# A change to a kernel

A Trainium2 kernel in raw Bass. Each change is traced through the code before it is run; then its result is given, and at the end why.

## The inputs

From the reference program:

~~~python
kernel_name = 'mk_gnn_resnorm_d2_gnn_r32_6052f0'
~~~

The reference program's inputs, by name, type and shape:

~~~text
x: float32 [3125, 128]
src: int32 [103125]
dst: int32 [103125]
edge_attr_20: float32 [103125, 20]
edge_weight: float32 [103125]
L0_gnn_W_in: float32 [128, 128]
L0_gnn_b_in: float32 [128]
L0_gnn_Wf1: float32 [20, 128]
L0_gnn_bf1: float32 [128]
L0_gnn_Wf2: float32 [128, 128]
L0_gnn_bf2: float32 [128]
L0_gnn_Wo1: float32 [128, 128]
L0_gnn_bo1: float32 [128]
L0_gnn_Wo2: float32 [128, 128]
L0_gnn_bo2: float32 [128]
L1_gnn_W1_w: float32 [128, 128]
L1_gnn_W1_b: float32 [128]
L1_gnn_W2_w: float32 [128, 128]
L1_gnn_W2_b: float32 [128]
L1_gnn_Watt_w: float32 [128, 128]
L1_gnn_Watt_b: float32 [128]
L1_gnn_a: float32 [256, 1]
~~~

## The kernel

This version passes the check below. Parts that the changes do not touch are left out, as marked.

~~~python
import math
from contextlib import ExitStack
import concourse.bass as bass
from concourse import mybir
F32 = mybir.dt.float32
BF16 = mybir.dt.bfloat16
I32 = mybir.dt.int32
I16 = mybir.dt.int16
U8 = mybir.dt.uint8
ALU = mybir.AluOpType
ACT = mybir.ActivationFunctionType
AX = mybir.AxisListType.X
P = 128
N, D = 3125, 128
NB = -(-N // P)
NP = NB * P
CB = 5
NC = NB // CB
CN = CB * P
Q = 126
QN = NB * Q
CQ = CB * Q
# ... lines 23 to 29 left out
TQ = HALF // P
TG = WG // P
PAD_DST = 4095
MR = D + 2
W = 6
KT = 3
NK = QN // W
# ... lines 37 to 43 left out
YARD = 17536
# ... lines 45 to 49 left out
HG = 5
HB = NB // HG
WN = 42
NWIN = -(-NP // WN)
RW = D + 1
# ... lines 55 to 70 left out
XR = 4
# ... lines 72 to 84 left out
CR = 4
EARLY = 2
TWICE = 8
def build(nc, a, out):
    ctx = ExitStack()
    with ctx:
        def sb(name, shape, dt=F32):
            return ctx.enter_context(nc.sbuf_tensor(name, shape, dt))
        def sem(name):
            return ctx.enter_context(nc.semaphore(name))
# ... lines 95 to 110 left out
        ps_d = ctx.enter_context(nc.psum_tensor("ps_d", [P, 2, 512], F32))
# ... lines 112 to 130 left out
        w1x = sb("w1x", [P, MR])
# ... lines 132 to 139 left out
        b1x = sb("b1x", [1, MR])
# ... lines 141 to 143 left out
        cf_left = sb("cf_left", [1, D])
        cf_split = sb("cf_split", [1, 3, TQ, D], BF16)
        cf3 = sb("cf3", [P, TQ * D], BF16)
        wa2b = sb("wa2b", [P, P])
        agg_t = sb("agg_t", [P, NP])
        last_bases = sb("last_bases", [1, NB], I32)
        last_away = sb("last_away", [P, NB, KS[NS - 1] + 1])
        added = sems("added", XR)
        def scattered(r, halves):
            return 16 * sum(min(TQ, REAL - k * TQ) for k in range(r, halves, XR))
        def all_added(eng, halves):
            for r in range(XR):
                eng.wait_ge(added[r], scattered(r, halves))
        yard = sb("yard", [P, YARD])
        LK = KS[NS - 1]
        LATE_TILES = NB * LK + CB
        LATE_AT = [w * LK + max(0, w - (NB - CB)) for w in range(NB + 1)]
        LATE_K = [KF[NS - 1][w] for w in range(NB)]
        CHUNK_K = [LATE_K[c * CB] for c in range(NC)]
# ... lines 163 to 168 stand in the diff
            return eng.dma_start(late[:, LATE_AT[w]:LATE_AT[w] + LATE_K[w], :],
                                 table[NS - 1][bass.ds(base, LATE_K[w] * P), :].rearrange("(k p) d -> p k d", p=P)
                                 ).then_inc(late_in[w // CB], 16)
        edges = ctx.enter_context(ExitStack())
        def held(name, shape, dt=F32):
            return edges.enter_context(nc.sbuf_tensor(name, shape, dt))
        win_i = held("win_i", [P, NWIN], I32)
        win_off = held("win_off", [P, NWIN])
        src_col = held("src_col", [P, NT], I32)
        lo_f = held("lo_f", [P, NT])
        pos = held("pos", [P, NT], I32)
        bases = held("bases", [1, NS * NB], I32)
        bases_f = held("bases_f", [1, NS * NB])
        tot_row = held("tot_row", [1, NS * NB])
        tot_all = held("tot_all", [P, NS * NB])
        rounds = held("rounds", [1, 1], I32)
        passes = held("passes", [1, 1], I32)
        slot = held("slot", [P, NS, KM])
        away = held("away", [P, NS, NB, KM])
# ... lines 188 to 200 left out
        def window(first, w):
            start = nc.s_assert_within((first + w * WN) * 3, 0, (NP - WN) * 3, skip_runtime_bounds_check_because=(
                "base_row is at most NP - WN * (number of windows)"))
            return bass.ds(start, 3 * WN)
        def off_slots():
            for s in range(NS):
                k = KS[s] + 1
                ins = nc.vector.tensor_tensor(away[:, s, :, 0:k], slot[:, s, 0:k].unsqueeze(1).to_broadcast([P, NB, k]),
                                              tot_all[:, s * NB:(s + 1) * NB].unsqueeze(2).to_broadcast([P, NB, k]),
# ... lines 210 to 222 left out
        def plots(first):
            at = [first]
            def plot(shape, dt=F32, size=4):
                rows, count = shape[0], math.prod(shape[1:])
                words = -(-count * size // 4)
                flat = yard[0:rows, at[0]:at[0] + words]
                at[0] += words
                assert at[0] <= YARD
                if dt is not F32:
                    flat = flat.bitcast(dt)[:, 0:count]
                if len(shape) == 2:
                    return flat
                names = "abc"[0:len(shape) - 1]
                return flat.rearrange(f"p ({' '.join(names)}) -> p {' '.join(names)}",
                                      **{n: k for n, k in zip(names, shape[1:])})
            return plot, at
        plot, after = plots(0)
        win1 = plot([P, NB, NT], BF16, 2)
        tri_bf = plot([P, P], BF16, 2)
        sel = plot([R2, NB], BF16, 2)
        first_2 = plot([R2, NT], BF16, 2)
        early, _ = plots(after[0])
        dst_in_rows = early([NG, WG], I32)
        own = plot([P, NB, P])
        lo_i = plot([P, NT], I32)
        share = plot([1, NS * NB])
        slot_i = plot([P, KM], I32)
        round_i = plot([1, RMAX], I32)
        round_n = plot([1, RMAX])
        share_top = plot([1, 1])
# ... lines 253 to 258 stand in the diff
        blk_key = plot([P, NK])
        tid = plot([P, SC])
        iota_two = plot([P, (P + KW) // 2])
        iota_lo = iota_two.bitcast(BF16)[:, 0:P]
        iota_key = iota_two.bitcast(BF16)[:, P:P + KW]
        tile_of = plot([P, NK, KT], I16, 2)
        shared = after[0]
        plot, after = plots(shared)
        dst7 = plot([P, SC, P], I32)
        src7 = plot([P, SC, P], I32)
        work_i = plot([P, 3, SC * P], I32).rearrange("p u (c n) -> p u c n", c=SC)
        dst7_f = plot([P, SC, P])
        sixth = plot([P, SC, P])
        block6 = plot([P, SC, P])
        in6 = plot([P, SC, P])
        high = plot([P, SC])
        low = plot([P, SC])
        high_col = plot([P, SC])
        low_col = plot([P, SC])
        blk_first = plot([P, NK])
# ... lines 279 to 285 left out
        plot, _ = plots(shared)
        under = plot([P, 2 * SC, NK], BF16, 2).rearrange("p (u c) n -> p u c n", u=2)
        plot, _ = plots(shared + 5 * SC * P)
# ... lines 289 to 292 left out
        plot, after = plots(shared)
        key2 = plot([P, NPAIR, 2], BF16, 2)
        lo2 = plot([P, NPAIR, 2], BF16, 2)
        paired = after[0]
        pick = plot([P, SC, NPAIR], BF16, 2)
        plot, _ = plots(paired)
# ... lines 299 to 331 left out
        def own_product(b, k, bank):
# ... lines 333 to 336 left out
            for w in range(w0, w0 + nw):
                mm = nc.tensor.matmul(bank[:, (w - w0) * n:(w - w0 + 1) * n], sel[:, w:w + 1].to_broadcast([R2, P]), first_2[:, t0:t0 + n],
# ... lines 339 to 351 left out
        with ExitStack() as prep:
            def tmp(name, shape, dt=F32):
                return prep.enter_context(nc.sbuf_tensor(name, shape, dt))
# ... lines 355 to 373 left out
            RK_PREP = 17
# ... lines 375 to 378 left out
            x_in = sem("x_in")
# ... lines 380 to 397 left out
            rk = sem("rk")
# ... lines 399 to 409 left out
            def _(sp):
                sp.dma_start(w_in[:], a["L0_gnn_W_in"]).then_inc(x_in, 16)
                sp.dma_start(b_in_b[:], a["L0_gnn_b_in"].partition_broadcast(P)).then_inc(x_in, 16)
                sp.dma_start(x_t[:], a["x_t"]).then_inc(x_in, 16)
# ... lines 414 to 446 left out
                firsts = [value(sp, ctrl[0:1, i:i + 1], NP - WN) for i in range(2)]
                sp.wait_ge(wrote, 16 * (NS + NC - 1))
                sp.wait_ge(h_end_out, 16)
                for i in range(2):
                    sp.dma_start(h_win[:, i, :], h_rows[window(firsts[i], 0), :]).then_inc(win_in[i], 16)
# ... lines 452 to 461 left out
            def _(act):
# ... lines 463 to 471 left out
                def split_cf(k):
                    act.wait_ge(small, 14 + k)
                    left = (cf_row, cf_left, cf_left)[k]
                    nc.scalar.activation(cf_split[:, k, :, :], left[:].unsqueeze(1).to_broadcast([1, TQ, D]),
                                         ACT.Copy).then_inc(cf_ready, 1)
                def high_h(c):
                    act.wait_ge(h_here, c + 1)
                    nc.scalar.activation(h3(c)[:, :, 0:D], h_sum[:, c % 2, :, :],
                                         ACT.Copy).then_inc(h_hi, 1)
                def middle_h(c):
                    act.wait_ge(h_rest, c + 1)
                    nc.scalar.activation(h3(c)[:, :, D:2 * D], h_left[:, c % 2, :, :],
                                         ACT.Copy).then_inc(h_mid, 1)
                nc.scalar.preload_act_table_set("natural_log_exp_and_others")
                act.wait_ge(small, 1)
                nc.scalar.activation(agg_t[:], ones[:, 0:1].to_broadcast([P, NP]), ACT.Copy, scale=0.0).then_inc(agg_zero, 1)
# ... lines 488 to 502 left out
            def _(pool):
# ... lines 504 to 534 left out
                pool.wait_ge(rk, 3)
# ... lines 536 to 541 left out
            def _(pe):
# ... lines 543 to 554 left out
                pe.wait_ge(rk, 3)
# ... lines 556 to 567 left out
                pe.wait_ge(x_in, 48)
                h_chunk(0)
                pe.wait_ge(rk, 4)
# ... lines 571 to 577 left out
                pe.wait_ge(rk, 6)
# ... lines 579 to 596 left out
                pe.wait_ge(rk, 7)
# ... lines 598 to 607 left out
                pe.wait_ge(rk, 11)
# ... lines 609 to 612 left out
                pe.wait_ge(rk, 12)
# ... lines 614 to 616 left out
            def _(dve):
# ... lines 618 to 623 left out
                def rank_link(ins):
                    ranked[0] += 1
                    ins.then_inc(rk, 1)
                    dve.wait_ge(rk, ranked[0])
                def rows_h(c):
# ... lines 629 to 632 left out
                    nc.vector.tensor_tensor(h_sum[:, c % 2, :, :], h_bank(c).rearrange("p (b d) -> p b d", d=D),
                                            b_in_b[:].unsqueeze(1).to_broadcast([P, CB, D]), ALU.add).then_inc(h_here, 1)
# ... lines 635 to 684 left out
                assert done[0] == 4
# ... lines 686 to 697 left out
                assert ranked[0] == 4
# ... lines 699 to 711 left out
                assert done[0] == 12
# ... lines 713 to 721 left out
                assert ranked[0] == 6
# ... lines 723 to 726 left out
                assert done[0] == 13
# ... lines 728 to 730 left out
                assert ranked[0] == 7
                first_sums(0, RB[1])
                first_parts(0, RB[1])
                assert ranked[0] == 11
# ... lines 735 to 738 left out
                assert done[0] == 14
                nc.vector.tensor_copy(w1x[:, MR - 1:MR], s[:, 256:257])
                nc.vector.tensor_copy(b1x[:, D:D + 1], ones_row[:, 0:1])
                nc.vector.tensor_copy(b1x[:, MR - 1:MR], s[0:1, 260:261])
# ... lines 743 to 749 left out
                assert done[0] == 16
# ... lines 751 to 753 left out
                assert done[0] == 17
# ... lines 755 to 760 left out
                assert ranked[0] == 12
# ... lines 762 to 768 left out
                assert ranked[0] == RK_PREP
        steps = ctx.enter_context(ExitStack())
        ended = sem("ended")
        with ExitStack() as conv:
            def tmp(name, shape, dt=F32):
                return conv.enter_context(nc.sbuf_tensor(name, shape, dt))
# ... lines 775 to 777 left out
            x_rows = tmp("x_rows", [P, XR, TQ, RW])
# ... lines 779 to 790 left out
            assert P + NK + SC + KW + MAXP <= QT_LATE * P
# ... lines 792 to 880 left out
            def acc(first, count=1):
                return ps_d[:, 0, first * P:(first + count) * P]
# ... lines 883 to 889 left out
            RK_ALL = RK_PREP + 8
# ... lines 891 to 910 left out
            def cells(j, first):
                return stage[:, j, :, first:first + GB * W].rearrange("p h (b d) -> p b h d", d=W)
# ... lines 913 to 931 left out
            def keys(b):
                t0, t1 = BANKS[b]
                n = t1 - t0
                return nc.vector.tensor_tensor(
                    key2[:, t0 * TP:t1 * TP, :].rearrange("p (b k) u -> p b k u", k=KT),
                    ps_d[:, 0, 0:n * TP].rearrange("p (b k) -> p b k", k=KT).unsqueeze(3).to_broadcast(
                        [P, n * NKT, KT, 2]),
                    blk_key[:, t0 * NKT:t1 * NKT].unsqueeze(2).unsqueeze(3).to_broadcast([P, n * NKT, KT, 2]),
                    ALU.subtract)
            def los(b):
                t0, t1 = BANKS[b]
                n = (t1 - t0) * TP
                return nc.scalar.activation(lo2[:, t0 * TP:t1 * TP, :],
                                            ps_d[:, 1, 0:n].unsqueeze(2).to_broadcast([P, n, 2]), ACT.Copy)
            def one_hots(buf, pair, lo_numbers, key_numbers):
                at = pair if isinstance(pair, slice) else bass.ds(pair, GP)
                nc.vector.tensor_tensor(
                    oh_lo[:, buf, :, :].rearrange("p g (n u) -> p g n u", u=2),
                    lo2[:, at, :].unsqueeze(2).to_broadcast([P, GP, P // 2, 2]),
                    lo_numbers.rearrange("p (n u) -> p n u", u=2).unsqueeze(1).to_broadcast([P, GP, P // 2, 2]),
                    ALU.is_equal)
                return nc.vector.tensor_tensor(
                    oh_key[:, buf, :, :].rearrange("p g (n u) -> p g n u", u=2),
                    key2[:, at, :].unsqueeze(2).to_broadcast([P, GP, KW // 2, 2]),
                    key_numbers.rearrange("p (n u) -> p n u", u=2).unsqueeze(1).to_broadcast([P, GP, KW // 2, 2]),
# ... lines 957 to 973 left out
            def _(sp):
                n_win = value(sp, ctrl[0:1, NG:NG + 1], NWIN, 1)
                def load_window(i):
                    first = value(sp, ctrl[0:1, i:i + 1], NP - WN)
                    sp.dma_start(h_win[:, i % 2, :], h_rows[window(first, 0), :]).then_inc(win_in[i % 2], 16)
# ... lines 979 to 1019 left out
                def more_windows():
# ... lines 1021 to 1027 left out
                    with sp.Fori(0, NG) as i:
# ... lines 1029 to 1033 left out
                        first = value(sp, ctrl[0:1, bass.ds(i, 1)], NP - WN)
                        with sp.Fori(0, n_win) as w:
                            sp.wait_ge(win_used, i * n_win + w + 1)
                            sp.dma_start(h_win[:, 0, :], h_rows[window(first, w), :]).then_inc(g_win, 16)
# ... lines 1038 to 1044 left out
                def more_rounds(count, first):
                    with sp.Fori(0, count) as r:
                        sp.wait_ge(m_set, r * 2 + 2)
                        stand_alone(sp)
                        whole_round(r * (NS * NB) + first)
                with sp.If(n_win < 2):
                    one_window(range(MID // 2))
                with sp.If(n_win > 1):
# ... lines 1053 to 1055 left out
                    sp.wait_ge(rk, RK_ALL)
# ... lines 1057 to 1060 left out
                with sp.If(n_win < 2):
                    sp.wait_ge(rk, RK_ALL)
                    n_round = value(sp, rounds[0:1, 0:1], RMAX + 1, 1)
                    one_window(range(MID // 2, NG))
                    rest_of_window()
                    with sp.If(n_round > 1):
                        sp.wait_ge(back_out, len(SETS))
                        all_added(sp, NH)
                        more_rounds(n_round - 1, 0)
                for j in range(2):
                    sp.wait_ge(c_out[j], (NB + 1 - j) // 2 * 32)
                with sp.If(n_pass > 1):
                    with sp.Fori(1, n_pass) as k:
                        sp.wait_ge(l_key, k * len(BANKS))
                        stand_alone(sp)
                        with sp.Fori(0, NB) as t:
                            at = k * NB + t
                            sp.dma_start(stage[:, 0:1, :, :], c_tab[bass.ds(t, 1)].rearrange("a p h n -> p a h n")).then_inc(l_in, 16)
                            sp.wait_ge(l_add, at * TGR + (1 - NB) * TGR)
                            sp.dma_start(c_tab[bass.ds(t, 1)].rearrange("a p h n -> p a h n"),
                                         stage[:, 0:1, :, :]).then_inc(l_out, 16)
                            sp.wait_ge(l_mask, at + 1 - NB)
                            sp.dma_start(m_tab[bass.ds(t, 1)].rearrange("a p h n -> p a h n"),
# ... lines 1084 to 1095 stand in the diff
                def hidden(j, rows):
                    return nc.tensor.matmul(ps_v[:, j, :], wf1[:], rows, start=True, stop=True)
                def bias(j):
                    nc.tensor.matmul(ps_wh[:, j, 0, :], ones3[:], cf3[:], start=True, stop=False, skip_group_check=True)
                def gather(j, bank, rows, first_window):
                    for q in range(TQ):
                        mm = nc.tensor.matmul(ps_wh[:, bank, 1, q * D:(q + 1) * D], onehot_t[:, j, q * P:(q + 1) * P],
                                              rows, start=first_window and q == 0, stop=False,
                                              skip_group_check=True)
                    return mm
                def second(j):
                    for q in range(TQ):
                        mm = nc.tensor.matmul(ps_wh[:, j, 0, q * D:(q + 1) * D], filt[:, j, q * P:(q + 1) * P], wf2[:],
                                              start=False, stop=True, skip_group_check=True)
                    return mm
                def first_layer(k):
                    i, j = k // 2, k % 2
                    pe.wait_ge(f_in[i % 2], (i // 2 + 1) * 16)
                    pe.wait_ge(filt_done, k - 1)
# ... lines 1115 to 1239 left out
                def more_rounds(count, first):
                    with pe.Fori(0, count) as r:
                        whole_round(r * (NS * NB) + first)
                with pe.If(n_win < 2):
                    one_window(range(MID))
                with pe.If(n_win > 1):
                    more_windows()
                    whole_round(0, NS - 1)
                    pe.wait_ge(rk, RK_ALL)
# ... lines 1249 to 1252 left out
                with pe.If(n_win < 2):
                    pe.wait_ge(rk, RK_ALL)
# ... lines 1255 to 1276 left out
            def _(act):
                n_win = value(act, ctrl[0:1, NG:NG + 1], NWIN, 1)
                def weighted_h(j, bank, t):
                    for q in range(TQ):
                        copy = nc.scalar.activation(h_edge[:, j, q, :], ps_wh[:, bank, 1, q * D:(q + 1) * D], ACT.Copy,
# ... lines 1282 to 1286 left out
                def count_group(g):
# ... lines 1288 to 1291 left out
                    nc.scalar.activation(cells(t % 2, n * GB * W), counted(count_bank), ACT.Copy)
# ... lines 1293 to 1306 left out
                def put_lo(r, at):
                    return nc.scalar.activation(x_rows[:, r, :, D:RW], lo_f[:, at].rearrange("p (q a) -> p q a", a=1),
                                                ACT.Copy)
# ... lines 1310 to 1363 left out
            def _(dve):
# ... lines 1365 to 1372 left out
                def product(j, r):
                    return nc.vector.tensor_tensor(x_rows[:, r, :, 0:D],
# ... lines 1375 to 1395 left out
                def compare(out, lo, count, numbers):
                    return nc.vector.tensor_tensor(out, lo.unsqueeze(2).to_broadcast([P, count, P]),
                                                   numbers.unsqueeze(1).to_broadcast([P, count, P]), ALU.is_equal)
# ... lines 1399 to 1431 left out
                def table_link(ins):
                    tabled[0] += 1
                    ins.then_inc(rk, 1)
                    dve.wait_ge(rk, tabled[0])
# ... lines 1436 to 1440 left out
                def ranges_part(r):
# ... lines 1442 to 1463 left out
                    if r == 5:
# ... lines 1465 to 1467 left out
                        assert ranged[0] == CS_HIGH
# ... lines 1469 to 1483 left out
                    if r == 8:
                        link(nc.vector.tensor_tensor_scan(low_run, low_row, low_row, float(PAD_DST), ALU.min, ALU.min))
                        assert ranged[0] == CS_RUN
# ... lines 1487 to 1497 left out
                    if r == 11:
                        link(under_parts(0, 4, SC))
                        assert ranged[0] == CS_UNDER
# ... lines 1501 to 1504 left out
                    if r == 13:
# ... lines 1506 to 1511 left out
                        assert ranged[0] == CS_BELOW
# ... lines 1513 to 1525 left out
                    if r == 16:
# ... lines 1527 to 1529 left out
                        assert ranged[0] == CS_PASSES
# ... lines 1531 to 1550 left out
                def into(m):
# ... lines 1552 to 1556 left out
                    for c0, c1 in zip(runs, runs[1:]):
# ... lines 1558 to 1560 left out
                def rest_of_tables():
# ... lines 1562 to 1582 left out
                    assert tabled[0] == RK_ALL
# ... lines 1584 to 1663 left out
                def more_rounds(count, first):
                    with dve.Fori(0, count) as r:
# ... lines 1666 to 1673 left out
                        whole_round(r * (NS * NB) + first)
# ... lines 1675 to 1725 left out
            def _(pool):
# ... lines 1727 to 1738 left out
                def one_window():
                    for s in range(NS):
                        for k in range(2 * GS[s], 2 * GS[s + 1]):
# ... lines 1742 to 1745 left out
                            for q in range(min(TQ, REAL - k * TQ)):
                                scatter(s, pos[:, k * TQ + q:k * TQ + q + 1],
                                        x_rows[:, k % XR, q, :]).then_inc(added[k % XR], 16)
                def more_windows():
                    pool.sem_inc(g_room, 1)
                    for s in range(NS):
                        with pool.Fori(GS[s], min(GS[s + 1], NG - 1)) as i:
# ... lines 1753 to 1755 left out
                            for j in range(2):
                                for q in range(TQ):
                                    scatter(s, pos_now[:, j, q:q + 1], x_rows[:, j, q, :]).then_inc(g_put, 16)
# ... lines 1759 to 1762 left out
                    for t in range((NG - 1) * TG, REAL):
                        j, q = divmod(t - (NG - 1) * TG, TQ)
                        scatter(NS - 1, pos_now[:, j, q:q + 1], x_rows[:, j, q, :]).then_inc(g_put, 16)
# ... lines 1766 to 1776 left out
        x1 = room[:, 0, :].rearrange("p (b d) -> p b d", d=D)
        x1_t = room[:, 1, :]
        loan = sb("loan", [P, QN + NB * MR])
        s2_b = loan[:, 0:QN]
        msg_sb = loan[:, QN:QN + NB * MR].rearrange("p (b m) -> p b m", m=MR)
        gates = sb("gates", [P, QN])
# ... lines 1783 to 1806 left out
        def refined(pool, mv, c, stats_done, rough, refine, rstd_done, before):
# ... lines 1808 to 1811 left out
            nc.gpsimd.tensor_tensor(ln_var[0:Q, r], mv[:, r, 1], ln_eps[0:Q, 0:1].to_broadcast([Q, CB]),
                                    ALU.add).then_inc(refine, 1)
            nc.gpsimd.tensor_scalar(ln_back[0:Q, r], mv[:, r, 0], -1.0, None, ALU.mult).then_inc(refine, 1)
            pool.wait_ge(rough, 2 * (before + c) + 2)
            pool.wait_ge(refine, n + 2)
            nc.gpsimd.tensor_tensor(ln_var[0:Q, r], ln_var[0:Q, r], here, ALU.mult).then_inc(refine, 1)
            pool.wait_ge(refine, n + 3)
            nc.gpsimd.tensor_tensor(ln_var[0:Q, r], ln_var[0:Q, r], here, ALU.mult).then_inc(refine, 1)
            pool.wait_ge(refine, n + 4)
            nc.gpsimd.tensor_scalar(ln_var[0:Q, r], ln_var[0:Q, r], -0.5, 1.5, ALU.mult, ALU.add).then_inc(refine, 1)
            pool.wait_ge(refine, n + 5)
            nc.gpsimd.tensor_tensor(here, ln_var[0:Q, r], here, ALU.mult).then_inc(refine, 1)
            pool.wait_ge(refine, n + 6)
            nc.gpsimd.tensor_tensor(ln_back[0:Q, r], ln_back[0:Q, r], here, ALU.mult).then_inc(rstd_done, 1)
        def slots(flat, rows, width):
            return flat[0:rows, 0:CB * P].rearrange("p (b n) -> p b n", n=P)[:, :, 0:width]
        with ExitStack() as nodes:
            def tmp(name, shape, dt=F32):
                return nodes.enter_context(nc.sbuf_tensor(name, shape, dt))
            bent = gates[:, :].rearrange("p (a k n) -> p a k n", a=5, k=2)
            n_abs = bent[:, 0, :, :]
            n_log = bent[:, 1:3, :, :]
            n_pos = bent[:, 3:5, :, :]
# ... lines 1835 to 1841 stand in the diff
            b1_b = tmp("b1_b", [P, MR])
            s2_lows = tmp("s2_lows", [P, NC])
            s2_low = tmp("s2_low", [P, 1])
            low_less = tmp("low_less", [P, 1])
            low_gate = tmp("low_gate", [P, 1])
            s1_top = tmp("s1_top", [P, 1])
            s1_all = tmp("s1_all", [1, 1])
            gate_top = tmp("gate_top", [P, 1])
            s1_bias = tmp("s1_bias", [P, 1])
            s2_bias = tmp("s2_bias", [P, 1])
            part_bias = tmp("part_bias", [P, 1])
            eps_part = tmp("eps_part", [P, 1])
            best = tmp("best", [P, NB])
            none_low = tmp("none_low", [P, NB])
            raised = tmp("raised", [P, NB])
            cand = tmp("cand", [P, NB])
            cand_max = tmp("cand_max", [P, 1])
            all_max = tmp("all_max", [1, 1])
            top_e = tmp("top_e", [P, 1])
            top_bent = tmp("top_bent", [P, 1])
            eps_bias = tmp("eps_bias", [P, 1])
            eps_raw = tmp("eps_raw", [Q, NB])
            eps_col = tmp("eps_col", [Q, NB])
# ... lines 1865 to 1886 stand in the diff
            late_ones = sem("late_ones")
            late_sum = sem("late_sum")
            late_out = sem("late_out")
            z_mm = sem("z_mm")
            z_sum = sem("z_sum")
            stats_done = sem("stats_done")
            rough = sem("rough")
            refine = sem("refine")
            rstd_done = sem("rstd_done")
            x1_done = sem("x1_done")
            xt_mm = sem("xt_mm")
            xt_done = sem("xt_done")
            xt_zero = sem("xt_zero")
            s2_mm = sem("s2_mm")
            s2_lowest = sem("s2_lowest")
            s2_done = sem("s2_done")
            msg_mm = sem("msg_mm")
            msg_done = sem("msg_done")
            gm = sem("gm")
# ... lines 1906 to 1911 left out
            c_here = sems("c_here", CR)
# ... lines 1913 to 1935 left out
            def num(c, b, n):
                return ps_wh[0:Q, c % 2, b // 3, b % 3 * MR:b % 3 * MR + n]
            def sums_of(c, k):
                n = (3, 2)[k]
                return ps_wh[0:Q, c % 2, k, 0:n * MR].rearrange("p (b m) -> p b m", m=MR)[:, :, 0:D + 1]
            def part_of(n, c, b):
                return n[:, c % 2, :, :].rearrange("p k n -> p (k n)")[:, b * Q:(b + 1) * Q]
            z_flat = ps_v_flat
# ... lines 1944 to 1948 left out
            def o1_banks():
                return ps_wh[:, 1, :, 0:CQ // 2]
            def s2_banks():
                return ps_wh[:, 0, :, 0:CQ // 2]
            def msg_bank(k):
                return ps_wh[:, 1, k, 0:(3, 2)[k] * MR]
            @block.sync
            def _(sp):
                def load_mask(g):
                    if g >= 2:
                        sp.wait_ge(linked_done, (g - 1) * HG)
                    else:
                        sp.wait_ge(late_sum, NC)
                    sp.dma_start(mask[:, g % 2, :, :, :],
                                 m_tab[:, :, g * HG:(g + 1) * HG, :].rearrange("t p h n -> p t h n")).then_inc(
                                     mask_in[g % 2], 16)
                def load_counts(n):
                    c, h = UNITS[n]
                    if n >= CR:
                        sp.wait_ge(a_used, n - CR + 1)
                    else:
                        last = (n + 1) * CB * HG * Q
                        sp.wait_ge(late_sum, next((w // CB + 1 for w in range(NB) if LATE_AT[w + 1] * RW >= last), NC))
# ... lines 1972 to 1983 stand in the diff
                                          (masks - 1) * HG <= BESTS[n - CR]):
                        load_mask(masks)
                        masks += 1
                    load_counts(n)
                assert masks == HB
                whole = N // Q
                for c in range(NC):
                    sp.wait_ge(norm_done, c + 1)
                    if c == NC - 1:
                        sp.wait_ge(summed, 2 * NC + 1)
                    n = min(CB, whole - c * CB)
                    sp.dma_start(out[c * CQ:c * CQ + n * Q, :].rearrange("(b p) d -> p b d", p=Q),
                                 y[:, c * CB:c * CB + n, :]).then_inc(stored, 16)
                sp.dma_start(out[whole * Q:N, :], y[0:N - whole * Q, whole, :]).then_inc(stored, 16)
                sp.wait_ge(stored, (NC + 1) * 16)
            @block.gpsimd
            def _(pool):
                pool.wait_ge(ended, 1)
# ... lines 2002 to 2013 stand in the diff
                    refined(pool, mv2, c, stats_done, rough, refine, rstd_done, NC)
            @block.tensor
            def _(pe):
                def sums(c):
                    pe.wait_ge(late_ones, 2 * c + 2)
                    need(pe, late_out, c)
                    n = CHUNK_K[c]
                    for b in range(CB):
                        for k in range(n):
                            mm = nc.tensor.matmul(acc(c)[:, b * P:(b + 1) * P], late[:, LATE_AT[c * CB + b] + k, 0:D],
                                                  late_one[:, c % 2, b * n + k, :], start=k == 0, stop=k == n - 1,
                                                  skip_group_check=True)
                    mm.then_inc(late_sum, 1)
                def o1(c):
                    pe.wait_ge(late_out, c + 1)
                    if c:
                        pe.wait_ge(soft, 4 * c - 1)
                    for k in range(2):
                        mm = nc.tensor.matmul(o1_banks()[:, k, :], wo1[:],
                                              agg_t[:, c * CQ + k * (CQ // 2):c * CQ + (k + 1) * (CQ // 2)], start=True, stop=True)
                    mm.then_inc(o1_mm, 1)
                def z(c):
                    pe.wait_ge(soft, 4 * c + 4)
                    need(pe, z_sum, c)
                    for b in range(CB):
                        o = z_flat[0:Q, b * P:(b + 1) * P]
# ... lines 2040 to 2043 left out
                def turn(c):
                    pe.wait_ge(x1_done, c + 1)
                    need(pe, xt_done, c)
                    for b in range(CB):
                        mm = nc.tensor.matmul(turn_flat[:, b * P:b * P + Q],
                                              x1[0:Q, c * CB + b, :], ident[0:Q, 0:Q], is_transpose=True)
                    mm.then_inc(xt_mm, 1)
                def s2(c):
# ... lines 2052 to 2054 left out
                    for k in range(2):
                        mm = nc.tensor.matmul(s2_banks()[:, k, :], wa2b[:],
                                              x1_t[:, c * CQ + k * (CQ // 2):c * CQ + (k + 1) * (CQ // 2)],
                                              start=True, stop=True)
                    mm.then_inc(s2_mm, 1)
                def message(c):
                    pe.wait_ge(xt_done, min(c + 2, NC))
                    if c == NC - 1:
                        pe.wait_ge(xt_zero, 2)
                    pe.wait_ge(soft, 4 * NC - 1)
                    need(pe, msg_done, c)
                    for b in range(CB):
                        mm = nc.tensor.matmul(msg_bank(b // 3)[:, b % 3 * MR:(b % 3 + 1) * MR],
# ... lines 2068 to 2099 left out
                nc.tensor.matmul(ps_d[:, 1, P:2 * P], ones_row[:, 0:P], c2row[:], start=True, stop=True).then_inc(c2_mm, 1)
                nc.tensor.matmul(ps_d[:, 1, 2 * P:2 * P + MR], ones_row[:, 0:P], b1x[:], start=True,
                                 stop=True).then_inc(c2_mm, 1)
# ... lines 2103 to 2134 left out
                for n, (c, h) in enumerate(UNITS):
                    if c == 0:
                        pe.wait_ge(msg_scaled, (h + 1) * HG)
                    if h == 0 and c >= 2:
                        pe.wait_ge(raw_done, c - 1)
                    for k in range(HG):
                        pe.wait_ge(w_done, n * HG + k + 1)
                        for b in range(CB):
                            mm = nc.tensor.matmul(num(c, b, D + 1), c_in[:, n % CR, b, k, :], msg_sb[:, h * HG + k, 0:D + 1],
                                                  start=h == 0 and k == 0 and b % 3 == 0, stop=h == HB - 1 and k == HG - 1,
# ... lines 2145 to 2161 left out
            def _(act):
                def gate_chunk(c):
                    nc.scalar.activation(gates[:, c * CQ:(c + 1) * CQ], s2_b[:, c * CQ:(c + 1) * CQ], ACT.Exp,
                                         bias=s2_bias[:, 0:1], scale=SLOPE - 1.0).then_inc(gates_done, 1)
                def keep(c):
                    act.wait_ge(a_used, (c + 1) * HB)
                    nc.scalar.activation(raw[:, c, 0:3, :], sums_of(c, 0), ACT.Copy)
                    nc.scalar.activation(raw[:, c, 3:CB, :], sums_of(c, 1), ACT.Copy).then_inc(raw_done, 1)
                def divided(c):
                    act.wait_ge(inv_done, 2 * c + 2)
                    need(act, nt_mm, c)
                    for b in range(CB if c < NC - 1 else ACT_DIVIDES):
                        o = raw[:, c, b, 0:D] if c < KEPT else num(c, b, D)
                        ins = nc.scalar.activation(neigh[:, b, :], o, ACT.Copy, scale=inv[:, b:b + 1])
                    ins.then_inc(neigh_done, 1)
                def slope(c):
                    act.wait_ge(y_mm, c + 1)
                    need(act, summed, 2 * c)
                    nc.scalar.activation(sloped[:, :, :], out_flat(c)[0:Q, 0:CB * P].rearrange("p (b d) -> p b d", d=D),
                                         ACT.Copy, scale=SLOPE).then_inc(slope_done, 1)
                def softplus(c):
# ... lines 2183 to 2185 left out
                        act.wait_ge(z_mm, c - 1)
                    need(act, soft, n)
                    nc.scalar.activation(n_abs[:, :, :], o1_banks(), ACT.Abs, bias=bo1[:, 0:1]).then_inc(soft, 1)
                    act.wait_ge(soft, n + 1)
                    nc.scalar.activation(n_exp[:, :, :], n_abs[:, :, :], ACT.Exp, scale=-1.0).then_inc(soft, 1)
                    nc.scalar.activation(n_pos[:, c % 2, :, :], o1_banks(), ACT.Relu, bias=bo1[:, 0:1]).then_inc(soft, 1)
                    act.wait_ge(soft, n + 2)
                    nc.scalar.activation(n_log[:, c % 2, :, :], n_exp[:, :, :], ACT.Ln, bias=1.0).then_inc(soft, 1)
                def normal(c, first=0, last=CB):
                    act.wait_ge(rstd_done, NC + c + 1)
                    for k in range(c * CB + first, c * CB + last):
                        ins = nc.scalar.activation(y[:, k, :], y[:, k, :], ACT.Identity, bias=ln_back[0:Q, k:k + 1],
                                                   scale=ln_rstd[0:Q, k:k + 1])
                    return ins
                def turned_rows(c):
                    act.wait_ge(xt_mm, c + 1)
                    nc.scalar.activation(x1_t[:, c * CQ:(c + 1) * CQ].rearrange("p (b n) -> p b n", n=Q),
                                         slots(turn_flat, P, Q), ACT.Copy).then_inc(xt_done, 1)
                def score_rows(c):
# ... lines 2205 to 2217 stand in the diff
                act.wait_ge(xt_zero, 1)
                inverse_deviation(act, mv, 0, stats_done, rough, 0)
                inverse_deviation(act, mv, 1, stats_done, rough, 0)
                softplus(3)
                turned_rows(0)
                softplus(4)
                inverse_deviation(act, mv, 2, stats_done, rough, 0)
                turned_rows(1)
                inverse_deviation(act, mv, 3, stats_done, rough, 0)
                score_rows(0)
                turned_rows(2)
                inverse_deviation(act, mv, 4, stats_done, rough, 0)
                score_rows(1)
                turned_rows(3)
                score_rows(2)
                turned_rows(4)
                score_rows(3)
                score_rows(4)
                act.wait_ge(gm, GM_S1 + 5)
                act.wait_ge(msg_done, NC)
                nc.scalar.activation(s1_gate[:], msg_sb[:, :, MR - 1], ACT.Exp, bias=s1_bias[:, 0:1],
                                     scale=1.0 - SLOPE).then_inc(parts_done, 1)
                nc.scalar.activation(s1_part[:], msg_sb[:, :, MR - 1], ACT.Exp, bias=part_bias[:, 0:1],
# ... lines 2241 to 2243 left out
                for b in range(NB):
                    nc.scalar.activation(msg_sb[:, b, 0:D + 1], msg_sb[:, b, 0:D + 1], ACT.Copy,
# ... lines 2246 to 2270 left out
                normal(NC - 1, 0, ACT_LAST).then_inc(norm_done, 1)
            @block.vector
            def _(dve):
                def ones(c):
                    dve.wait_ge(late_in[c], CB * 16)
                    if c >= 2:
                        dve.wait_ge(late_sum, c - 1)
                    n, at = CHUNK_K[c], LATE_AT[c * CB]
                    nc.vector.scalar_tensor_tensor(late_lo[:, c % 2, :, 0:n], last_away[:, c * CB:(c + 1) * CB, 0:n], 1000.0,
                                                   late[:, at:at + CB * n, D].rearrange("p (b k) -> p b k", k=n), ALU.mult,
                                                   ALU.add).then_inc(late_ones, 1)
                    dve.wait_ge(late_ones, 2 * c + 1)
                    nc.vector.tensor_tensor(late_one[:, c % 2, 0:CB * n, :].rearrange("p (b k) n -> p b k n", k=n),
                                            late_lo[:, c % 2, :, 0:n].unsqueeze(3).to_broadcast([P, CB, n, P]),
                                            iota_f[:, :].unsqueeze(1).unsqueeze(1).to_broadcast([P, CB, n, P]),
                                            ALU.is_equal).then_inc(late_ones, 1)
                def into(c):
                    dve.wait_ge(late_sum, c + 1)
                    o = agg_t[:, c * CB * P:(c + 1) * CB * P]
# ... lines 2290 to 2299 stand in the diff
                    dve.wait_ge(s2_done, c + 1)
                    nc.vector.tensor_reduce(s2_lows[:, c:c + 1], s2_b[:, c * CQ:(c + 1) * CQ], AX,
                                            ALU.min).then_inc(s2_lowest, 1)
                def message_rows(c):
                    dve.wait_ge(msg_mm, c + 1)
                    for k, n in ((0, 3), (1, 2)):
                        at = c * CB + 3 * k
                        ins = nc.vector.tensor_tensor(msg_sb[:, at:at + n, :], msg_bank(k).rearrange("p (b d) -> p b d", b=n),
                                                      b1_b[:, :].unsqueeze(1).to_broadcast([P, n, MR]), ALU.add)
                    ins.then_inc(msg_done, 1)
                def normal_rows(c):
                    dve.wait_ge(rstd_done, c + 1)
                    for k in range(c * CB, (c + 1) * CB):
# ... lines 2313 to 2318 stand in the diff
                ones(2)
                into(1)
                ones(3)
                into(2)
                ones(4)
                into(3)
                rows(0)
                rows(1)
                normal_rows(0)
                into(4)
                normal_rows(1)
                rows(2)
                rows(3)
                normal_rows(2)
                rows(4)
                normal_rows(3)
                message_rows(0)
                lows(0)
                normal_rows(4)
                message_rows(1)
# ... lines 2339 to 2349 left out
                def masked_best(h):
                    if h % HG == 0:
                        dve.wait_ge(mask_in[h // HG % 2], (h // HG // 2 + 1) * 16)
                    if h >= 2:
                        dve.wait_ge(linked_done, h - 1)
                    nc.vector.tensor_tensor_reduce(linked[:, h % 2, :].rearrange("p (t n) -> p t n", n=Q),
                                                   mask[:, h // HG % 2, :, h % HG, :],
                                                   s2_b.rearrange("p (t n) -> p t n", n=Q), 1.0, 0.0, ALU.mult,
                                                   ALU.max, best[:, h:h + 1]).then_inc(linked_done, 1)
                def weights(n):
# ... lines 2360 to 2364 left out
                    dve.wait_ge(c_here[n % CR], (n // CR + 1) * 16)
                    for k in range(HG):
                        counts_here = c_in[:, n % CR, :, k, :]
                        nc.vector.scalar_tensor_tensor(counts_here,
                                                       gates[:, c * CQ:(c + 1) * CQ].rearrange("p (t n) -> p t n", n=Q),
                                                       s1_gate[:, h * HG + k:h * HG + k + 1], counts_here, ALU.max,
                                                       ALU.mult).then_inc(w_done, 1)
                def candidates():
                    dve.wait_ge(linked_done, NB)
                    nc.vector.tensor_scalar(none_low[:], best[:], 0.5, LOW, ALU.is_lt, ALU.mult)
                    link(nc.vector.scalar_tensor_tensor(raised[:], best[:], low_less[:, 0:1], msg_sb[:, :, MR - 1], ALU.add,
# ... lines 2376 to 2378 left out
                    assert done[0] == GM_MAX
# ... lines 2380 to 2382 left out
                def guard_bias():
# ... lines 2384 to 2387 left out
                    assert done[0] == GM_EPS
# ... lines 2389 to 2428 left out
                def mix(c):
                    dve.wait_ge(nt_mm, c + 1)
                    need(dve, y_mm, c)
                    x = x1_t[:, c * CQ:(c + 1) * CQ].rearrange("p (b n) -> p b n", n=Q)
# ... lines 2433 to 2436 left out
                def finish_rows(c):
# ... lines 2438 to 2442 left out
                    nc.vector.tensor_tensor(y[:, c * CB:(c + 1) * CB, :], steep[:, :, :],
                                            x1[0:Q, c * CB:(c + 1) * CB, :], ALU.add).then_inc(summed, 1)
# ... lines 2445 to 2452 left out
                link(nc.vector.tensor_reduce(s1_top[:], msg_sb[:, :, MR - 1], AX, ALU.max))
                assert done[0] == GM_S1
# ... lines 2455 to 2457 left out
                assert done[0] == GM_S1 + 2
# ... lines 2459 to 2465 left out
                assert done[0] == GM_S1 + 5
                link(nc.vector.scalar_tensor_tensor(eps_part[:], part_bias[:], LN_GUARD, s1_bias[:], ALU.add, ALU.add))
                masked_best(1)
                assert EARLY == 2
# ... lines 2470 to 2496 left out
def kernel(**inputs):
# ... lines 2498 to 2508 left out
    arrays = {
        "x_rows": x, "x_t": x.T,
# ... lines 2511 to 2528 left out
~~~

## The check

Each version is built for the chip and then run in the instruction-level simulator with its race detector on. The run must end, and the outputs must be finite and agree with the reference within bounds. A version can fail by a data race, a semaphore race, a deadlock, NaN or inf, wrong values, a read of memory that it has not written, or a refusal by the build. The simulator fills memory that was never written with NaN and refuses most reads of bytes that still belong to an earlier tile.

## Change 1, to the kernel above

~~~diff
--- before.py
+++ after.py
@@ -163,6 +163,8 @@
         assert LATE_AT[NB] == LATE_TILES and all(LATE_K[w] == CHUNK_K[w // CB] for w in range(NB))
         late = yard[:, 0:LATE_TILES * RW].rearrange("p (t d) -> p t d", d=RW)
         late_in = sems("late_in", NC)
+        LATE_BY_ACT = [w for w in range(NB) if w % CB < 2]
+        LATE_BY_SP = [w for w in range(NB) if w % CB >= 2]
         def last_base(eng, w):
             return value(eng, last_bases[0:1, w:w + 1], TS[NS - 1] * P)
         def load_late(eng, base, w):
@@ -253,6 +255,9 @@
         over = plot([1, RMAX])
         extra_r = plot([1, 1])
         h3_end = plot([P, CB, 3 * D], BF16, 2)
+        X_AT = NB * HG * Q * CR * CB // NB + CQ
+        x_res = yard[:, X_AT:X_AT + NB * D].rearrange("p (b d) -> p b d", d=D)
+        x_node_in = sem("x_node_in")
         plot, after = plots(0)
         key_part = plot([P, 3, SC * P], BF16, 2).rearrange("p u (c n) -> p u c n", c=SC)
         lo_part = plot([P, SC, P], BF16, 2)
@@ -1084,12 +1089,13 @@
                                          linked_now[:, 0:1, :, :]).then_inc(l_out, 16)
                             sp.wait_ge(l_out, at * 32 + (1 - NB) * 32)
                             stand_alone(sp)
-                firsts = [last_base(sp, w) for w in range(CB)]
+                sp.dma_start(x_res[0:Q], a["x_rows"][0:QN, :].rearrange("(b p) d -> p b d", p=Q)).then_inc(x_node_in, 16)
+                firsts = [last_base(sp, w) for w in LATE_BY_SP]
                 sp.wait_ge(c_mm, NGR)
                 sp.wait_ge(c_sb, NGR)
                 all_added(sp, NH)
-                for w in range(CB):
-                    load_late(sp, firsts[w], w)
+                for first, w in zip(firsts, LATE_BY_SP):
+                    load_late(sp, first, w)
             @block.tensor
             def _(pe):
                 n_win = value(pe, ctrl[0:1, NG:NG + 1], NWIN, 1)
@@ -1835,7 +1841,6 @@
             mask_room = tmp("mask_room", [P, 2 * NB * HG * Q], U8)
             mask = mask_room[:, :].rearrange("p (u t h n) -> p u t h n", u=2, t=NB, h=HG)
             linked = agg_t[:, 0:QN].bitcast(BF16).rearrange("p (u n) -> p u n", u=2)
-            c2_b = tmp("c2_b", [P, D])
             st = tmp("st", [Q, CB, 6])
             mv = tmp("mv", [Q, NB, 2])
             mv2 = tmp("mv2", [Q, NB, 2])
@@ -1865,22 +1870,22 @@
             plot, after = plots(0)
             c_in = plot([P, CR * CB * HG * Q]).rearrange("p (r b h n) -> p r b h n", r=CR, b=CB, h=HG)
             assert LATE_TILES * RW <= after[0]
+            n_exp = plot([P, 2, CQ // 2])
+            assert after[0] == X_AT
             neigh = plot([P, CB, D])[0:Q]
             prod = plot([P, CQ])
             total = plot([P, CQ])
             sloped = plot([P, CB, D])[0:Q]
             steep = plot([P, CB, D])[0:Q]
-            n_exp = plot([P, 2, CQ // 2])
             late_lo = tmp("late_lo", [P, 2, CB, LK + 1])
             late_one = mask_room[:, 0:8 * CB * (LK + 1) * P].bitcast(F32).rearrange("p (u t n) -> p u t n", u=2, n=P)
             raw = tmp("raw", [Q, NC - 2, CB, D + 1])
             denom = tmp("denom", [Q, CB])
             inv = tmp("inv", [Q, CB])
             y = x1[0:Q, :, :]
-            x_in = sem("x_node_in")
             mask_in = sems("mask_in", 2)
             c2_mm = sem("c2_mm")
-            c2_sb = sem("c2_sb")
+            b1_sb = sem("b1_sb")
             x_c2 = sem("x_c2")
             o1_mm = sem("o1_mm")
             soft = sem("soft")
@@ -1972,12 +1977,7 @@
                     sp.dma_start(c_in[:, n % CR, :, :, :],
                                  c_tab[c * CB:(c + 1) * CB, :, h * HG:(h + 1) * HG, :].rearrange("t p h n -> p t h n")
                                  ).then_inc(c_here[n % CR], 16)
-                for w in range(CB, 2 * CB):
-                    load_late(sp, last_base(sp, w), w)
                 sp.wait_ge(ended, 1)
-                sp.dma_start(x1[0:Q, :, :], a["x_rows"][0:QN, :].rearrange("(b p) d -> p b d", p=Q)).then_inc(x_in, 16)
-                for w in range(3 * CB, NB):
-                    load_late(sp, last_base(sp, w), w)
                 masks = 0
                 for n in range(len(UNITS)):
                     while masks < HB and (masks < 2 and n == masks + 2 or masks >= 2 and n >= CR and
@@ -2002,12 +2002,6 @@
                 all_added(pool, NH)
                 nc.gpsimd.memset(ln_eps[:], EPS).then_inc(xt_zero, 1)
                 nc.gpsimd.memset(x1_t[:, QN:NP], 0.0).then_inc(xt_zero, 1)
-                pool.wait_ge(x_in, 16)
-                pool.wait_ge(c2_sb, 1)
-                for c in range(NC):
-                    xs = x1[0:Q, c * CB:(c + 1) * CB, :]
-                    nc.gpsimd.tensor_tensor(xs, xs, c2_b[0:Q, :].unsqueeze(1).to_broadcast([Q, CB, D]),
-                                            ALU.add).then_inc(x_c2, 1)
                 for c in range(NC):
                     refined(pool, mv, c, stats_done, rough, refine, rstd_done, 0)
                 for c in range(NC - 1):
@@ -2205,13 +2199,14 @@
                     act.wait_ge(s2_mm, c + 1)
                     nc.scalar.activation(s2_b[:, c * CQ:(c + 1) * CQ].rearrange("p (k n) -> p k n", k=2), s2_banks(),
                                          ACT.Copy).then_inc(s2_done, 1)
+                act.wait_ge(rk, RK_ALL)
+                firsts = [last_base(act, w) for w in LATE_BY_ACT]
                 act.wait_ge(ended, 1)
                 all_added(act, NH)
-                for w in range(2 * CB, 3 * CB):
-                    load_late(act, last_base(act, w), w)
+                for first, w in zip(firsts, LATE_BY_ACT):
+                    load_late(act, first, w)
                 act.wait_ge(c2_mm, 2)
-                nc.scalar.activation(c2_b[:], ps_d[:, 1, P:2 * P], ACT.Copy)
-                nc.scalar.activation(b1_b[:], ps_d[:, 1, 2 * P:2 * P + MR], ACT.Copy).then_inc(c2_sb, 1)
+                nc.scalar.activation(b1_b[:], ps_d[:, 1, 2 * P:2 * P + MR], ACT.Copy).then_inc(b1_sb, 1)
                 softplus(0)
                 softplus(1)
                 softplus(2)
@@ -2290,10 +2285,10 @@
                     nc.vector.tensor_tensor(o, acc(c), o, ALU.add).then_inc(late_out, 1)
                 def rows(c):
                     dve.wait_ge(z_mm, c + 1)
-                    dve.wait_ge(x_c2, c + 1)
-                    xs = x1[0:Q, c * CB:(c + 1) * CB, :]
-                    nc.vector.tensor_tensor(xs, z_flat[0:Q, 0:CB * P].rearrange("p (b d) -> p b d", d=D), xs,
-                                            ALU.add).then_inc(z_sum, 1)
+                    dve.wait_ge(x_c2, 1)
+                    nc.vector.tensor_tensor(x1[0:Q, c * CB:(c + 1) * CB, :],
+                                            z_flat[0:Q, 0:CB * P].rearrange("p (b d) -> p b d", d=D),
+                                            x_res[0:Q, c * CB:(c + 1) * CB, :], ALU.add).then_inc(z_sum, 1)
                     dve.wait_ge(z_sum, c + 1)
                     stats(dve, x1, st, mv, c, stats_done, 0)
                 def lows(c):
@@ -2313,6 +2308,11 @@
                         ins = nc.vector.tensor_scalar(x1[0:Q, k, :], x1[0:Q, k, :], mv[:, k, 0:1], ln_rstd[0:Q, k:k + 1],
                                                       ALU.subtract, ALU.mult)
                     ins.then_inc(x1_done, 1)
+                dve.wait_ge(x_node_in, 16)
+                dve.wait_ge(c2_mm, 1)
+                nc.vector.tensor_tensor(x_res[0:Q], x_res[0:Q],
+                                        ps_d[0:Q, 1, P:2 * P].unsqueeze(1).to_broadcast([Q, NB, D]),
+                                        ALU.add).then_inc(x_c2, 1)
                 ones(0)
                 ones(1)
                 into(0)
~~~

### Trace

1. The hunks, in diff order.
- Setup: lists `LATE_BY_ACT` (w % 5 < 2, 10 entries) and `LATE_BY_SP` (15 entries).
- Yard: `X_AT`, `x_res` over 25*128 words, semaphore `x_node_in`.
- Conv sync: DMA into `x_res` before the `c_mm`, `c_sb` and `added` waits; 15 bases; 15 late loads.
- Nodes: `c2_b` dropped, `n_exp` moved ahead of `neigh`, `c2_sb` renamed `b1_sb`, old `x_in` dropped.
- Nodes sync: late loads of chunks 1, 3 and 4 and the x load into `x1` dropped.
- Pool: the five adds of `c2_b` dropped.
- Scalar: wait on `rk`, 10 bases, 10 loads, only `b1_b` copied from PSUM.
- Vector: `rows` adds `x_res`; a new first instruction adds `ps_d[0:Q, 1, P:2 * P]` into `x_res`.

2. Late lists. w = 0, 1, 5, 6, ..., 20, 21 go to scalar; 2, 3, 4, 7, 8, 9, ..., 22, 23, 24 go to sync. Every w from 0 to 24 occurs once. Each chunk c receives 2*16 + 3*16 = 80 on `late_in[c]`, and `dve.wait_ge(late_in[c], CB * 16)` waits for 80. The Trainium skill warns that a partial count says nothing about which bytes landed when DMAs share a semaphore. Here the wait is the full total of all five, so it can be met only when all are in. Closed by `CB * 16`.

3. Who wrote `last_bases` before scalar reads it? Scalar adds `act.wait_ge(rk, RK_ALL)`, and `table_link` in the vector block raises `rk` up to `RK_ALL`. Sync passes the same wait in its window branches. The writing line is not printed, but `RK_ALL` is the final value asserted in `rest_of_tables`. Both queues run `all_added` before reading the table. Holding 15 bases at once depends on a register limit that the printed text does not give; no finding rests on it.

4. Yard arithmetic. `c_in` takes 4*5*5*126 = 12600 words. `n_exp` takes 630 and ends at 13230. `X_AT` = 25*5*126*4*5//25 + 630 = 12600 + 630 = 13230, so the assertion holds. `x_res` takes 3200 and ends at 16430, below 17536. Then `neigh` 640, `prod` 630, `total` 630, `sloped` 640, `steep` 640 end at 16410. All bounds hold.

5. Does `n_exp` at 12600..13230 meet `late` or `c_in`? The assertion `LATE_TILES * RW <= after[0]`, placed before `n_exp`, bounds `late` by 12600, and the last ring slot ends at 12600. Scalar writes `n_exp` after `act.wait_ge(ended, 1)`. Closed.

6. Do `neigh` and the others overwrite `x_res` too early? `rows(4)` is on the vector queue before the message rows. `divided` waits for `inv_done`, far later in the chain, after sums over weights that depend on `msg_sb`. The vector reads are over by then.

7. Does the `x_res` DMA land on live conv data? It is issued after `sp.wait_ge(c_out[j], (NB + 1 - j) // 2 * 32)`: 13*32 = 416 and 12*32 = 384, all 25 tables written out, and after `l_out` when there are more passes. A table goes out only when its counts are in `stage`, which come from the last counting matmuls; `key2`, `lo2` and `pick` have then been read. The plots of lines 299 to 331 are left out. The same holds for late chunks 2 to 4 being loaded by sync before `ended`: the printed `c_mm` and `c_sb` waits cover the counting data. No failure is shown.

8. Shape of the new rows: 25*126 = 3150 = QN rows, the same source range as the removed load. Partitions 0..125 and b = 0..24 are filled, and `rows(c)` reads exactly `x_res[0:Q, 5c:5c+5, :]`. Vector waits `x_node_in` for 16 first, a full count. Read after write on the same engine is guarded by `dve.wait_ge(x_c2, 1)`. `x1` is now first written by `rows(0)`, after `z_mm`, whose chain passes through `soft` and scalar's `ended` wait. Closed.

9. `b1_b` used to reach vector through `c2_sb`, pool and `x_c2`. No printed wait on `b1_sb` appears. Is `message_rows(0)` still ordered? It waits `msg_mm`, and tensor's `message` waits `soft` for 19 and `xt_done`, both raised by scalar instructions behind the `b1_b` copy. The Trainium skill says ScalarE's queue is strict FIFO, and the scalar instructions also chain through `soft`. Closed.

10. The new vector instruction has one SBUF input and one PSUM input, fp32, both from partition 0, output in SBUF. One PSUM input is legal. It precedes `ones(0)`, so tensor's `sums(0)`, which needs `late_ones` 2, cannot start until it has read. If `sums(0)` stood before the two c2 matmuls there would be a cycle; the lines directly before them are left out, and the printed ones show no such call.

11. Bank use of that instruction. Tensor issues, with no wait between them:
`nc.tensor.matmul(ps_d[:, 1, P:2 * P], ...)` then `c2_mm` = 1;
`nc.tensor.matmul(ps_d[:, 1, 2 * P:2 * P + MR], ..., b1x[:], ...)` then `c2_mm` = 2.
Columns 128..255 and 256..385 both lie in `ps_d[:, 1, :]`, one bank of 512 fp32. Vector does `dve.wait_ge(c2_mm, 1)` and reads columns 128..255. At count 1 the second matmul may still be writing the same bank on all four quadrants. Is anything else holding vector back? Only `x_node_in`, a DMA semaphore unrelated to tensor. Nothing orders the second matmul against the vector read.

12. The bytes are disjoint; does that matter? The Trainium skill's PSUM page says two engines on the same bank and quadrant at once raise a collision even at disjoint columns, and that ordering must be by bank. The old code read both products on scalar behind `act.wait_ge(c2_mm, 2)`, so no such pair existed.

13. A second pair: scalar reads columns 256..385 of that bank for `b1_b` behind `c2_mm` 2, while vector streams 3200 elements per partition from columns 128..255. The page counts reads against reads as collisions too. `b1_sb` is not waited for by vector before its read, and scalar does not wait for `x_c2`. This pair is unordered as well.

14. Do other places order by bank? `o1(c)` waits `soft` for 4c - 1 before rewriting its banks, `z(c)` needs `z_sum`, `message(c)` needs `msg_done`, and `keys` and `los` read separate banks on vector and scalar. The new read is the one printed place without such an order.

15. Weighing. Late counts, yard bounds, `x_res` content and the `b1_b` order all close. What remains is the unordered access to bank 1 of `ps_d`: the vector read against the second matmul is met first, then vector against scalar. It shows only if the detector judges by bank or the two overlap in time, since the bytes differ; the values would be right otherwise. The forecast is a PSUM bank conflict, with real uncertainty about whether the schedule or the detector exposes it.

Verdict before the run: it fails with a data race (chance of passing: 42 in 100).

### Result

The version failed with a data race.

~~~text
PsumBankConflict: PSUM bank conflict (core 0): DVE READ(ps_d) and the earlier PE WRITE(ps_d) both use PSUM bank 7, partitions 0-31, and nothing orders them: the earlier instruction is PE instruction #5208 and engine DVE is only synchronized with PE instructions through #5207.
Prior Instruction I-31263 :  PE Matmult out=[dt.float32@ps_d_set+768:[[1024, 128], [1, 130]]] in=[dt.float32@b1x_set:[[130, 1], [1, 130]], dt.float32@ones_row_set:[[512, 1], [1, 128]]] start_tensor_calc=True stop_tensor_calc=True tile_size=(32, 128) tile_position=(0, 0)  update:S[c2_mm]++1
Current Instruction I-32797 : DVE TensorTensor wait:S[c2_mm]>=1 out=[dt.float32@yard_set+13230:[[17536, 126], [1, 3200]]] in=[dt.float32@yard_set+13230:[[17536, 126], [1, 3200]], dt.float32@ps_d_set+640:[[1024, 126], [0, 25], [1, 128]]] op=AluOpType.add  update:S[x_c2]++1
~~~

## Trying a fix

Step 11 found it: PE #5208 is the `b1x` matmul that makes `c2_mm` 2, while the vector wait for 1 covers only #5207. Step 13's scalar read needs an order too; waiting for `b1_sb` supplies both, which `c2_mm` 2 alone would not.

~~~diff
--- before.py
+++ after.py
@@ -2310,5 +2310,5 @@
                     ins.then_inc(x1_done, 1)
                 dve.wait_ge(x_node_in, 16)
-                dve.wait_ge(c2_mm, 1)
+                dve.wait_ge(b1_sb, 1)
                 nc.vector.tensor_tensor(x_res[0:Q], x_res[0:Q],
                                         ps_d[0:Q, 1, P:2 * P].unsqueeze(1).to_broadcast([Q, NB, D]),
~~~

Scalar raises `b1_sb` on completing its bank read, which follows `c2_mm` 2, so both matmuls and that read precede the vector add. `sums(0)` also stays behind both reads through `late_ones`. Vector now waits for scalar's `ended` and `added` waits; the printed scalar lines before the copy need nothing from the later vector rows, so a cycle is unlikely. The main risk is a later fault in reused yard words or left-out bank use that the first stop hid. Chance of passing: 79 in 100.

The patched version failed with a data race.

~~~text
RaceCondition: Single-core race (core 0)
READ(ln_eps) without proper synchronization with prior op WRITE(ln_eps) which is Pool instruction #842, but this READ is only synchronized with Pool instructions through #35.
Prior Instruction I-31131 :  PL Memset wait:S[added3]>=3200 out=[dt.float32@ln_eps_set:[[1, 128], [1, 1]]] mode=Const constant=925353388  update:S[xt_zero]++1
Current Instruction I-31134 :  PL TensorTensor wait:S[stats_done]>=2 out=[dt.float32@ln_var_set:[[25, 126], [1, 5]]] in=[dt.float32@mv_set+1:[[50, 126], [2, 5]], dt.float32@ln_eps_set:[[1, 126], [0, 5]]] op=AluOpType.add  update:S[refine]++1
~~~

### A second try, on top of the first

The first fault is gone; a second one that it hid now shows. Pool #842 is the `ln_eps` memset; `refined` reads `ln_eps` behind `stats_done` 2, knowing Pool only through #35. Before the change, five Pool adds followed the memset and raised `x_c2`; each `rows(c)` waited for it before raising `stats_done`, so that count likely carried the memset's completion back to Pool. The change deleted those adds and let vector raise `x_c2`, which cut the chain. Scalar has its own `xt_zero` wait, and tensor waits for 2 before the last message; Pool has none. Program order is not enough: the Trainium skill's GPSIMD page puts a semaphore wait where a Q7 core reads another's output. A Pool wait for `xt_zero` 2, both memsets, covers every `refined` call.

~~~diff
--- before.py
+++ after.py
@@ -2003,4 +2003,5 @@
                 nc.gpsimd.memset(ln_eps[:], EPS).then_inc(xt_zero, 1)
                 nc.gpsimd.memset(x1_t[:, QN:NP], 0.0).then_inc(xt_zero, 1)
+                pool.wait_ge(xt_zero, 2)
                 for c in range(NC):
                     refined(pool, mv, c, stats_done, rough, refine, rstd_done, 0)
~~~

The two printed memsets raise `xt_zero` by 1 each, and the new wait stands after both, so it can be met without any other engine and cannot close a cycle. It precedes the `refined` loops for `mv` and `mv2`, so each `ln_eps` read is ordered. The run already passed the vector add and the first rows; what remains is another order that the deleted Pool adds supplied, or yard reuse by `neigh`, `prod` or `total`. Chance of passing: 84 in 100.

The patched version passed the check.

The run confirms both waits together. The first wait alone failed, the second alone was not run, and the patched version was not run on a chip. The patch supplies both missing orders. It gives up overlap of the `x_res` add with scalar's lines up to the `b1_b` copy, and the count 2 also covers the `x1_t` memset. "where a Q7 core reads another's output" misfits: memset and read both start at partition 0, so each core reads partitions it wrote.

## Why change 1 failed

The PSUM page of the Trainium skill gives the deciding rule: two engines are kept apart by bank and quadrant, not by address, reads against reads included. Before the change scalar alone read both products, behind `act.wait_ge(c2_mm, 2)`.

The second fault has another rule: a result needs an order before its use, on the same engine too, and the checker does not take queue order on Pool for it. By the printed waits on `x_c2` and the message's wait on `stats_done`, the way round through vector had protected `ln_eps`; the body of `stats`, which raises `stats_done`, is left out. That read stays on each core's own 16 partitions, so the GPSIMD page's hazard between cores is not shown for it, and harm on a chip is not shown either.

For the first fault a chip can be harmed: when the accesses overlap, the PSUM page reports `PSUM_COLLISION`, status 1004 and wrong data for colliding readers. Whether they would overlap in this kernel was not run.

The trace in hindsight. The forecast was right. Step 11 decided it. Step 13's pair was a second fault by the page; no run reported it, and the patched version orders it, since vector now waits for scalar's copy.

Step 15's doubt is settled: the checker judges by bank and by missing order. Step 1 lists "the five adds of `c2_b` dropped", but no step asked whether they had ordered `ln_eps`; that gap is what the second run stopped on. Step 10's possible cycle did not appear. Steps 3, 7 and 10 rested partly on left-out lines; step 6 named its chain loosely.

To carry over. When a read of one product in a PSUM bank moves to another engine, order it, before or after, against every matmul into that bank and quadrant, not only the one whose columns it reads. Do the same for any other engine's read or write of that bank and quadrant. When instructions are removed from a queue, look for what their semaphore had ordered besides their own data.
